# Attention phase: row-max path moved to a TensorE transpose, score steps regrouped from eight to six, fewer DMAs for the q/k stacks and the max rows, and slot orders rewritten

A Trainium2 kernel in raw Bass, reviewed for correctness before it was run.

## The reference

~~~python
import numpy as np
import jax
import jax.numpy as jnp
def _softmax(x, axis=-1):
    return jax.nn.softmax(x, axis=axis)
def _gelu(x):
    return jax.nn.gelu(x, approximate=True)
def _silu(x):
    return jax.nn.silu(x)
def _sigmoid(x):
    return jax.nn.sigmoid(x)
def _layernorm(x, axis=-1, eps=1e-05):
    m = jnp.mean(x, axis=axis, keepdims=True)
    v = jnp.var(x, axis=axis, keepdims=True)
    return (x - m) / jnp.sqrt(v + eps)
def _scatter_add(tgt, idx, src, axis=0):
    return tgt.at[idx].add(src)
def _segment_sum(src, seg, n):
    return jax.ops.segment_sum(src, seg, n)
kernel_name = 'mk_seq_preln_d1_jaxref_r8_418462'
def setup_inputs(seed: int=0):
    np.random.seed(seed)
    _w = jnp.asarray
    def _L0_attn_setup():
        import jax, jax.numpy as jnp
        import numpy as np
        key = jax.random.key(seed)
        k1, k2, k3 = jax.random.split(key, 3)
        B, S, D, N = (2, 256, 128, 16)
        H = D // N
        x = jax.random.normal(k1, (B, S, D), dtype=jnp.float32)
        W_qkv = jax.random.normal(k2, (N, D, 3 * H), dtype=jnp.float32) / np.sqrt(D).astype(np.float32)
        W_out = jax.random.normal(k3, (N, H, D), dtype=jnp.float32) / np.sqrt(D).astype(np.float32)
        return {'x': x, 'W_qkv': W_qkv, 'W_out': W_out}
    _L0_attn_in = _L0_attn_setup()
    def _L0_ffn_setup():
        import jax, jax.numpy as jnp
        import numpy as np
        E, K = (8, 2)
        B, S, H, F = (2, 256, 128, 512)
        EPS = 1e-12
        def _expert_ffn(xf, Wi_e, bi_e, Wg_e, bg_e, Wo_e, bo_e, g_e, b_e):
            h = jax.nn.gelu(xf @ Wi_e + bi_e, approximate=False) * jax.nn.sigmoid(xf @ Wg_e + bg_e)
            r = xf + (h @ Wo_e + bo_e)
            mu = jnp.mean(r, axis=-1, keepdims=True)
            var = jnp.mean(jnp.square(r - mu), axis=-1, keepdims=True)
            return (r - mu) * jax.lax.rsqrt(var + EPS) * g_e + b_e
        key = jax.random.key(seed)
        ks = jax.random.split(key, 8)
        s = 0.02
        return {'x': jax.random.normal(ks[0], (B, S, H), jnp.float32), 'Wr': jax.random.normal(ks[1], (H, E), jnp.float32) * s, 'br': jnp.zeros((E,), jnp.float32), 'Wi': jax.random.normal(ks[2], (E, H, F), jnp.float32) * s, 'bi': jnp.zeros((E, F), jnp.float32), 'Wg': jax.random.normal(ks[3], (E, H, F), jnp.float32) * s, 'bg': jnp.zeros((E, F), jnp.float32), 'Wo': jax.random.normal(ks[4], (E, F, H), jnp.float32) * s, 'bo': jnp.zeros((E, H), jnp.float32), 'gamma': jnp.ones((E, H), jnp.float32), 'beta': jnp.zeros((E, H), jnp.float32)}
    _L0_ffn_in = _L0_ffn_setup()
    _d = {'L0_attn_x': _L0_attn_in['x'], 'L0_attn_W_qkv': _L0_attn_in['W_qkv'], 'L0_attn_W_out': _L0_attn_in['W_out'], 'L0_ffn_Wr': _L0_ffn_in['Wr'], 'L0_ffn_br': _L0_ffn_in['br'], 'L0_ffn_Wi': _L0_ffn_in['Wi'], 'L0_ffn_bi': _L0_ffn_in['bi'], 'L0_ffn_Wg': _L0_ffn_in['Wg'], 'L0_ffn_bg': _L0_ffn_in['bg'], 'L0_ffn_Wo': _L0_ffn_in['Wo'], 'L0_ffn_bo': _L0_ffn_in['bo'], 'L0_ffn_gamma': _L0_ffn_in['gamma'], 'L0_ffn_beta': _L0_ffn_in['beta']}
    _x0 = _d['L0_attn_x']
    _d['L0_attn_x'] = jax.random.normal(jax.random.fold_in(jax.random.key(seed), 1), (16, 512, 128), dtype=_x0.dtype)
    del _x0
    return _d
def reference(L0_attn_x, L0_attn_W_qkv, L0_attn_W_out, L0_ffn_Wr, L0_ffn_br, L0_ffn_Wi, L0_ffn_bi, L0_ffn_Wg, L0_ffn_bg, L0_ffn_Wo, L0_ffn_bo, L0_ffn_gamma, L0_ffn_beta):
    def _L0_attn_ref(x, W_qkv, W_out):
        import jax, jax.numpy as jnp
        import numpy as np
        B, S, D = x.shape
        head_dim = W_qkv.shape[-1] // 3
        qkv = jnp.einsum('bsd,ndh->bnsh', x, W_qkv)
        q, k, v = jnp.split(qkv, 3, axis=-1)
        scale = jnp.asarray(1.0 / np.sqrt(head_dim), dtype=x.dtype)
        attn = jnp.einsum('bnqh,bnkh->bnqk', q, k) * scale
        mask = jnp.asarray(-10000000000.0, dtype=x.dtype) * (1.0 - jnp.tril(jnp.ones((S, S), dtype=x.dtype)))
        attn = jax.nn.softmax(attn + mask, axis=-1)
        out = jnp.einsum('bnqk,bnkh->bnqh', attn, v)
        out = out.reshape(B, -1, S)
        return jnp.einsum('bds,nhd->bsd', out, W_out)
    def _L0_ffn_ref(x, Wr, br, Wi, bi, Wg, bg, Wo, bo, gamma, beta):
        import jax, jax.numpy as jnp
        import numpy as np
        E, K = (8, 2)
        B, S, H, F = (2, 256, 128, 512)
        EPS = 1e-12
        def _expert_ffn(xf, Wi_e, bi_e, Wg_e, bg_e, Wo_e, bo_e, g_e, b_e):
            h = jax.nn.gelu(xf @ Wi_e + bi_e, approximate=False) * jax.nn.sigmoid(xf @ Wg_e + bg_e)
            r = xf + (h @ Wo_e + bo_e)
            mu = jnp.mean(r, axis=-1, keepdims=True)
            var = jnp.mean(jnp.square(r - mu), axis=-1, keepdims=True)
            return (r - mu) * jax.lax.rsqrt(var + EPS) * g_e + b_e
        b, s, h = x.shape
        T = b * s
        xf = x.reshape(T, h)
        probs = jax.nn.softmax(xf @ Wr + br, axis=-1)
        topw, topi = jax.lax.top_k(probs, K)
        topw = topw / jnp.sum(topw, axis=-1, keepdims=True)
        c = jnp.zeros((T, E), x.dtype).at[jnp.arange(T)[:, None], topi].set(topw)
        y = jax.vmap(_expert_ffn, in_axes=(None, 0, 0, 0, 0, 0, 0, 0, 0))(xf, Wi, bi, Wg, bg, Wo, bo, gamma, beta)
        out = jnp.einsum('te,eth->th', c, y)
        return out.reshape(b, s, h)
    x = L0_attn_x
    x = x + _L0_attn_ref(_layernorm(x, axis=-1), L0_attn_W_qkv, L0_attn_W_out)
    x = x + _L0_ffn_ref(_layernorm(x, axis=-1), L0_ffn_Wr, L0_ffn_br, L0_ffn_Wi, L0_ffn_bi, L0_ffn_Wg, L0_ffn_bg, L0_ffn_Wo, L0_ffn_bo, L0_ffn_gamma, L0_ffn_beta)
    return x
_drawn_inputs = setup_inputs
def setup_inputs(seed=0):
    import zlib
    import numpy as np
    out = dict(_drawn_inputs(seed))
    spreads = {'L0_ffn_br': (0.0, 0.1),
     'L0_ffn_bi': (0.0, 0.8),
     'L0_ffn_bg': (0.0, 0.8),
     'L0_ffn_bo': (0.0, 0.34),
     'L0_ffn_gamma': (1.0, 0.2),
     'L0_ffn_beta': (0.0, 0.1)}
    factors = {'L0_ffn_Wi': 5.908, 'L0_ffn_Wg': 8.0, 'L0_ffn_Wo': 5.387}
    for name, (base, spread) in spreads.items():
        noise = np.random.default_rng([zlib.crc32(name.encode()), seed]).standard_normal(out[name].shape)
        drawn = base * np.exp(spread * noise) if base else spread * noise
        out[name] = jnp.asarray(drawn.astype(out[name].dtype))
    for name, factor in factors.items():
        out[name] = (out[name] * factor).astype(out[name].dtype)
    return out
~~~

## The kernel before

This version passed the check below.

Parts that the change does not touch are left out, as marked.

~~~python
import concourse.bass as bass
from concourse import mybir
from contextlib import ExitStack
def attention_and_routed_experts(nc, x, w_qkv, w_out, wr, br, wi, bi, wg, bg, wo, bo, gamma, beta, out,
                                 BATCHES=16):
    F32, F32R, BF16, I32 = mybir.dt.float32, mybir.dt.float32r, mybir.dt.bfloat16, mybir.dt.int32
    ALU, ACT, AX = mybir.AluOpType, mybir.ActivationFunctionType, mybir.AxisListType
    B, S, D = x.shape
    NH, _, HD3 = w_qkv.shape
    HD = HD3 // 3
    E, _, F = wi.shape
    P = 128
    NT = S // P
    G = 4
    NG = NH // G
    GROUPS_ALL = BATCHES * NG
    R = 32
    TERMS = 3
    C = TERMS + 1
    MROW = TERMS
    SCALE = float(HD) ** -0.5
    LN_EPS, EXPERT_EPS = 1e-5, 1e-12
    MASK = -1e10
    ctx = ExitStack()
    with ctx:
        part = ctx
        def sb(name, shape, dt=F32):
            return part.enter_context(nc.sbuf_tensor(name, shape, dt))
        def pb(name, shape, dt=F32):
            return part.enter_context(nc.psum_tensor(name, shape, dt))
        def sem(name):
            return ctx.enter_context(nc.semaphore(name))
        xn2_d = nc.dram_tensor("xn2_scratch", (BATCHES * S, D), F32).ap()
        q_d = nc.dram_tensor("q_scratch", (NH * HD, C, S), F32).ap()
        k_d = nc.dram_tensor("k_scratch", (NH * HD, C, S), F32).ap()
        max_d = nc.dram_tensor("max_scratch", (2, P, R), F32).ap()
        att_d = nc.dram_tensor("att_scratch", (2, 2, NH, S // HD, 4 * HD), F32).ap()
        ident = sb("ident", [P, P])
        ones_mat = sb("ones_mat", [P, P])
        identb = sb("identb", [P, P], BF16)
        maskneg = sb("maskneg", [P, P], BF16)
        wq = sb("wq", [P, P])
        wk = sb("wk", [P, P])
        wv = sb("wv", [P, P])
        wout = sb("wout", [P, D])
        wsum = sb("wsum", [P, NG, 2, HD])
        minus_half = sb("minus_half", [P, 2 * NT])
        wr_sb = sb("wr_sb", [P, E])
# ... lines 49 to 56 left out
        nmean = sb("nmean", [P, NT])
        xn = sb("xn", [P, NT, D])
        xnT = sb("xnT", [P, S])
        q_hi = sb("q_hi", [P, S], F32R)
        q_lo = sb("q_lo", [P, S], F32R)
        k_hi = sb("k_hi", [P, S], F32R)
        k_lo = sb("k_lo", [P, S], F32R)
        q_stack = sb("q_stack", [P, NG, S], F32R)
        k_pad = sb("k_pad", [P, NH, S], F32R)
        v_aug = sb("v_aug", [P, 2, NT, NH, R])
        neg_max = sb("neg_max", [P, 2, R], F32R)
        neg_maxT = sb("neg_maxT", [P, 2, R])
        PT_OFF = [0, 512, 1024, 896]
        PT_COLS = 1280
        probs = sb("probs", [P, 2, G, PT_COLS])
        o_t = sb("o_t", [P, S // R, R])
        r_den = sb("r_den", [P, 2, HD])
        r_scale = sb("r_scale", [P, 2, HD])
        o_n = sb("o_n", [P, 2, 2, HD, HD])
        att = sb("att", [P, NH, 4 * HD])
        stats2 = sb("stats2", [P, NT, 6])
# ... lines 78 to 81 left out
        xn2T = sb("xn2T", [P, S])
        sa = pb("sa", [P, 2, 2, S])
        st = pb("st", [P, 2, S])
        pv = pb("pv", [P, S])
# ... lines 86 to 94 left out
                                                        sem("ln2_done"))
        misc_written = sem("misc_written")
        xT_done, hi_done, lo_done, vaug_done = sem("xT_done"), sem("hi_done"), sem("lo_done"), sem("vaug_done")
        zT_done, logits_done = sem("zT_done"), sem("logits_done")
        qk_stored = sem("qk_stored")
        stacked = [sem(f"stacked{g}") for g in range(NG)]
        max_stored = sem("max_stored")
        max_landed = [sem(f"max_landed{g}") for g in range(NG)]
        sa_written, sa_read = sem("sa_written"), sem("sa_read")
        maxT_done = sem("maxT_done")
        st_written, exp_done, masked = sem("st_written"), sem("exp_done"), sem("masked")
        pv_written, pv_read = sem("pv_written"), sem("pv_read")
        rden_done, rscale_done, on_done = sem("rden_done"), sem("rscale_done"), sem("on_done")
        on_stored = [sem(f"on_stored{k}") for k in range(2)]
        att_loaded, x1_done, xn2_stored = sem("att_loaded"), sem("x1_done"), sem("xn2_stored")
        NA, NB_ = 2 * NT, 3 * G
        HEAD_OF = (2, 3, 0, 1)
        SLOT = {
            0: "mT SR A0 B0 PV0 B1 A1 B2 AR XL A2 B3 PV1 B4 A3 B5 V A4 B6 PV2 B7 A5 B8 PV3 B9 out A6 B10 OT RC A7 B11 ON",
            1: "mT SR A0 B0 PV0 B1 A1 B2 A2 B3 PV1 B4 A3 B5 A4 B6 PV2 B7 ln2 A5 B8 PV3 B9 rs2 A6 B10 OT RC A7 B11 zn ON",
            2: "mT SR A0 B0 PV0 B1 A1 B2 zT A2 B3 PV1 B4 A3 B5 ln A4 B6 PV2 B7 LG A5 B8 PV3 B9 rs1 A6 B10 LGa OT RC A7 B11 xn ON",
            3: "mT SR A0 B0 PV0 B1 A1 B2 xT A2 B3 PV1 B4 A3 B5 Q A4 B6 Ql PV2 B7 A5 B8 K PV3 B9 A6 B10 Kl ST OT RC A7 B11 ON",
        }
        AHEAD = {"SR": 4, "A": 3, "mT": 2, "B": 1, "PV": 0, "OT": 0, "RC": 0, "ON": 0}
        BATCH_OF = {"ln": 2, "rs1": 2, "xn": 2, "xT": 2, "Q": 2, "Ql": 2, "K": 2, "Kl": 2, "ST": 2, "V": 1, "XL": 0,
                    "AR": -1, "out": -1, "ln2": -1, "rs2": -1, "zn": -1, "zT": -1, "LG": -1, "LGa": -1}
        FIRST = "ln rs1 xn xT Q Ql K Kl ST SR0 SR1 SR2 SR3 V"
        LAST = "AR out ln2 rs2 zn zT LG LGa"
        def schedule():
            for token in FIRST.split():
                kind = token if token in BATCH_OF else token.rstrip("0123456789")
                yield kind, 0, int(token[len(kind):] or 0)
            for s in range(-3, GROUPS_ALL):
                for token in SLOT[s % NG].split():
                    kind = token if token in BATCH_OF else token.rstrip("0123456789")
                    if kind in AHEAD:
                        n = s + AHEAD[kind]
                        if 0 <= n < GROUPS_ALL and not (kind == "SR" and n < NG):
                            yield kind, int(token[len(kind):] or 0), n
                    else:
                        b = s // NG + BATCH_OF[kind]
                        if 0 <= b < BATCHES:
                            yield kind, 0, b
            for token in LAST.split():
                yield token, 0, BATCHES - 1
        ORDER = list(schedule())
        MISC_USERS = ("xT", "Q", "K", "V", "zT", "LG")
        MISC_ORDER = [(kind, n) for kind, _, n in ORDER if kind in MISC_USERS]
        def misc_use(kind, b):
            return MISC_ORDER.index((kind, b)) + 1
        block = attention.enter_context(nc.Block())
        @block.sync
        def _(sp):
            def load_row(b):
                sp.dma_start(x_row[:, :, :], x[b, :, :].rearrange("(i p) d -> p i d", p=P)).then_inc(x_loaded, 16)
            def stack(b):
                if b > 0:
                    for g in range(NG):
                        sp.wait_ge(stacked[g], 16 * (1 + G) * b)
                for half, (hi, lo, to, terms) in enumerate(((q_hi, q_lo, q_d, (0, 1, 0)), (k_hi, k_lo, k_d, (0, 0, 1)))):
                    sp.wait_ge(hi_done, 2 * b + half + 1)
                    sp.wait_ge(lo_done, 2 * b + half + 1)
                    for c in range(TERMS):
                        sp.dma_start(to[:, c, :], (hi, lo)[terms[c]][:, :].bitcast(F32)).then_inc(qk_stored, 16)
            def load_group(n):
                b, g = n // NG, n % NG
                sp.wait_ge(qk_stored, 16 * 2 * TERMS * (b + 1))
                if b > 0:
                    sp.wait_ge(st_written, NB_ * (n - NG + 1))
                sp.dma_start(q_stack[:, g, :].bitcast(F32), q_d.rearrange("m c s -> (m c) s")[P * g:P * g + P, :])\
                    .then_inc(stacked[g], 16)
                for j in range(G):
                    sp.dma_start(k_pad[R * j:R * j + R, G * g + j, :].bitcast(F32),
                                 k_d.rearrange("m c s -> (m c) s")[P * g + R * j:P * g + R * j + R, :])\
                        .then_inc(stacked[g], 16)
            load_row(0)
# ... lines 171 to 175 left out
            sp.dma_start(wr_sb[:, :], wr).then_inc(w_loaded, 16)
            sp.dma_start(br_bc[:, :], br.rearrange("(a e) -> a e", a=1).broadcast_to([P, E])).then_inc(w_loaded, 16)
            sp.wait_ge(consts, 2)
            for fill, to in ((q_lo, q_d), (k_lo, k_d)):
                sp.dma_start(to[:, MROW, :], fill[:, :].bitcast(F32)).then_inc(rows_filled, 16)
            sp.wait_ge(rows_filled, 32)
            for kind, _, n in ORDER:
                if kind == "ST":
                    stack(n)
                elif kind == "SR":
                    load_group(n)
                elif kind == "xT" and n + 1 < BATCHES:
                    sp.wait_ge(ln1_done, n + 1)
                    load_row(n + 1)
                elif kind == "XL":
                    sp.dma_start(x_all[:, n * NT:(n + 1) * NT, :],
                                 x[n, :, :].rearrange("(p t) d -> p t d", t=NT)).then_inc(x_all_loaded[n % 2], 16)
                elif kind == "mT":
                    g = n % NG
                    sp.wait_ge(maxT_done, n + 1)
                    if n >= 2:
                        sp.wait_ge(max_landed[(n - 2) % NG], 16 * G * ((n - 2) // NG + 1))
                    sp.dma_start(max_d[n % 2, :, :], neg_maxT[:, n % 2, :]).then_inc(max_stored, 16)
                    sp.wait_ge(max_stored, 16 * (n + 1))
                    by_u = max_d[n % 2, :, :].rearrange("(u m) r -> m u r", m=R)
                    for j in range(G):
                        sp.dma_start(q_stack[R * j + MROW:R * j + MROW + 1, g, :].bitcast(F32)
                                     .rearrange("p (i u r) -> p i u r", i=NT, r=R),
                                     by_u[NT * j:NT * j + NT, :, :].unsqueeze(0)).then_inc(max_landed[g], 16)
                elif kind == "ON":
                    b, g = n // NG, n % NG
                    sp.wait_ge(on_done, n + 1)
                    if g == 0 and b >= 2:
                        sp.wait_ge(att_loaded, 16 * 2 * (b - 1))
                    sp.dma_start(att_d[b % 2, :, G * g:G * g + G, :, :]
                                 .rearrange("mm j (r u) f -> (j r) mm (u f)", u=2),
                                 o_n[:, n % 2, :, :, :].rearrange("p mm h m -> p mm (h m)"))\
                        .then_inc(on_stored[n % 2], 16)
                elif kind == "AR":
                    for stored in on_stored:
                        sp.wait_ge(stored, 16 * 2 * (n + 1))
                    if n > 0:
                        sp.wait_ge(x1_done, n)
                    for mm in range(2):
                        sp.dma_start(att[64 * mm:64 * mm + 64, :, :],
                                     att_d[n % 2, mm, :, :, :].rearrange("n p f -> p n f")).then_inc(att_loaded, 16)
                elif kind == "zn":
                    rows = xn2_d.rearrange("(b i p) d -> b p i d", p=P, i=NT)
                    sp.wait_ge(ln2_done, n + 1)
# ... lines 225 to 227 left out
        def _(pool):
# ... lines 229 to 234 left out
            c_(pool.memset(minus_half[:, :], -0.5))
            c_(pool.memset(ident[:, :], 0.0))
            c_(pool.affine_select(out=ident[:, :], in_=ident[:, :], compare_op=ALU.not_equal, fill=1.0, base=0,
                                  pattern=[[-1, P]], channel_multiplier=1))
            c_(pool.memset(ones_mat[:, :], 1.0))
            c_(pool.tensor_copy(identb[:, :], ident[:, :]))
            c_(pool.memset(maskneg[:, :], 0.0))
            c_(pool.affine_select(out=maskneg[:, :], in_=maskneg[:, :], compare_op=ALU.is_ge, fill=MASK, base=0,
                                  pattern=[[-1, P]], channel_multiplier=1))
            pool.sem_inc(consts, 1)
# ... lines 245 to 254 left out
            for kind, k, n in ORDER:
                if kind == "rs1":
                    inverse_deviation(n, var1_done, rstd1_done, rstd)
                elif kind == "rs2":
                    inverse_deviation(n, var2_done, rstd2_done, rstd2)
                elif kind == "xn":
                    if n > 0:
                        pool.wait_ge(misc_written, misc_use("xT", n - 1))
                    pool.wait_ge(nmean1_done, n + 1)
                    normalise(n, xn, lambda i: x_row[:, i, :], rstd1_done, rstd, nmean, ln1_done)
                elif kind == "B":
                    third, j = k // G, HEAD_OF[k % G]
                    pool.wait_ge(exp_done, NB_ * n + k + 1)
                    off, w = ((PT_OFF[0], 1), (PT_OFF[1], 1), (PT_OFF[3], 2))[third]
                    blk = probs[:, n % 2, j, off:off + w * P].rearrange("p (a q) -> p a q", q=P)
                    pool.affine_select(out=blk, in_=blk, compare_op=ALU.is_ge, fill=0.0, base=0,
                                       pattern=[[0, w], [1, P]], channel_multiplier=-1).then_inc(masked, 1)
                elif kind == "ON":
                    g = n % NG
                    by_m = o_t[:, :, :].rearrange("p (m u) c -> p u c m", u=2)
                    pool.wait_ge(rden_done, n + 1)
# ... lines 276 to 280 left out
                    pool.tensor_tensor(o_n[:, n % 2, :, :, :], by_m[:, :, 0:HD, :],
                                       r_scale[:, :, :].unsqueeze(2).broadcast_to([P, 2, HD, HD]),
                                       ALU.mult).then_inc(on_done, 1)
                elif kind == "out":
# ... lines 285 to 287 left out
                    pool.tensor_tensor(rows, rows, att[:, :, :].rearrange("p n (t m) -> p t n m", m=HD),
                                       ALU.add).then_inc(x1_done, 1)
                elif kind == "zn":
                    if n > 0:
                        pool.wait_ge(xn2_stored, 16 * n)
                        pool.wait_ge(misc_written, misc_use("zT", n - 1))
                    pool.wait_ge(nmean2_done, n + 1)
                    normalise(n, xn2, lambda i: x_all[:, n * NT + i, :], rstd2_done, rstd2, nmean2, ln2_done)
        @block.tensor
        def _(pe):
            def misc_free(kind, b):
                at = misc_use(kind, b) - 1
                if at:
                    before, b_ = MISC_ORDER[at - 1]
                    done, count = {"xT": (xT_done, b_ + 1), "Q": (lo_done, 2 * b_ + 1), "K": (lo_done, 2 * b_ + 2),
                                   "V": (vaug_done, b_ + 1), "zT": (zT_done, b_ + 1),
                                   "LG": (logits_done, b_ + 1)}[before]
                    pe.wait_ge(done, count)
            def transposes(src):
                for i in range(NT):
                    last = nc.tensor.transpose(misc[:, i * P:(i + 1) * P], src(i), ident[:, :])
                last.then_inc(misc_written, 1)
            def a_step(n, s):
                i, pair, g = NT - 1 - s // 2, s % 2, n % NG
                if s == 0:
                    pe.wait_ge(stacked[g], 16 * (1 + G) * (n // NG + 1))
                if n > 0 or s >= 2:
                    pe.wait_ge(sa_read, NA * n + s - 1)
                width = max(2 * P, P * (i + 1))
                for h in range(2):
                    nc.tensor.matmul(sa[:, s % 2, h, 0:width], q_stack[:, g, i * P:(i + 1) * P],
                                     k_pad[:, G * g + 2 * pair + h, 0:width], start=True, stop=True)
                for h in range(2):
                    last = nc.tensor.matmul(sa[:, s % 2, h, i * P:(i + 1) * P], identb[:, :], maskneg[:, :],
                                            start=False, stop=True, skip_group_check=True)
                last.then_inc(sa_written, 1)
            def b_step(n, t):
                third, j, g = t // G, HEAD_OF[t % G], n % NG
                if t == 0:
                    pe.wait_ge(max_landed[g], 16 * G * (n // NG + 1))
                if n > 0 or t >= 2:
                    pe.wait_ge(exp_done, NB_ * n + t - 1)
                for kk, at, w in ([(0, 0, 512)], [(1, 0, 384)], [(3, 0, 256), (2, 256, 256)])[third]:
                    last = nc.tensor.matmul(st[:, t % 2, at:at + w], k_pad[:, G * g + j, kk * P:(kk + 1) * P],
                                            q_stack[:, g, S - w:S], start=True, stop=True)
                last.then_inc(st_written, 1)
            def pv_part(n, kk):
                b, g = n // NG, n % NG
                if kk < 3:
                    pe.wait_ge(masked, NB_ * n + G * (kk + 1))
                if kk == 0:
                    pe.wait_ge(vaug_done, b + 1)
                    pe.wait_ge(pv_read, n)
                for j in range(G):
                    w = S - kk * P
                    last = nc.tensor.matmul(pv[R * j:R * j + R, kk * P:S], v_aug[:, b % 2, kk, G * g + j, :],
                                            probs[:, n % 2, j, PT_OFF[kk]:PT_OFF[kk] + w],
                                            start=(kk == 0), stop=True, skip_group_check=True)
                if kk == NT - 1:
                    last.then_inc(pv_written, 1)
            pe.wait_ge(consts, 2)
            pe.wait_ge(w_loaded, 16 * 6)
            nc.tensor.matmul(st[:, 0, 0:D], ones_mat[:, :], wout[:, :], start=True, stop=True).then_inc(wsum_written, 1)
            pe.wait_ge(wsum_done, 1)
            for kind, k, n in ORDER:
                if kind == "A":
                    a_step(n, k)
                elif kind == "B":
                    b_step(n, k)
                elif kind == "PV":
                    pv_part(n, k)
                elif kind == "xT":
                    misc_free("xT", n)
                    pe.wait_ge(ln1_done, n + 1)
                    transposes(lambda i: xn[:, i, :])
                elif kind in ("Q", "K"):
                    misc_free(kind, n)
                    pe.wait_ge(xT_done, n + 1)
                    nc.tensor.matmul(misc[:, :], (wq if kind == "Q" else wk)[:, :], xnT[:, :],
                                     start=True, stop=True).then_inc(misc_written, 1)
                elif kind == "V":
                    misc_free("V", n)
                    for i in range(NT):
                        last = nc.tensor.matmul(misc[:, i * P:(i + 1) * P], xnT[:, i * P:(i + 1) * P], wv[:, :],
                                                start=True, stop=True)
                    last.then_inc(misc_written, 1)
                elif kind == "zT":
                    misc_free("zT", n)
                    pe.wait_ge(ln2_done, n + 1)
                    transposes(lambda i: xn2[:, i, :])
                elif kind == "LG":
                    misc_free("LG", n)
                    for i in range(NT):
                        last = nc.tensor.matmul(misc[:, i * E:(i + 1) * E], xn2T[:, i * P:(i + 1) * P],
                                                wr_sb[:, :], start=True, stop=True)
                    last.then_inc(misc_written, 1)
        @block.scalar
        def _(act):
            act.wait_ge(consts, 2)
            for kind, k, n in ORDER:
                if kind == "xT":
                    act.wait_ge(misc_written, misc_use("xT", n))
                    if n > 0:
                        act.wait_ge(misc_written, misc_use("V", n - 1))
                    nc.scalar.activation(xnT[:, :], misc[:, :], ACT.Copy).then_inc(xT_done, 1)
                elif kind in ("Q", "K"):
                    if kind == "Q" and n > 0:
                        act.wait_ge(qk_stored, 16 * 2 * TERMS * n)
                    act.wait_ge(misc_written, misc_use(kind, n))
                    dst, scale = (q_hi, SCALE) if kind == "Q" else (k_hi, 1.0)
                    nc.scalar.activation(dst[:, :], misc[:, :], ACT.Copy, scale=scale).then_inc(hi_done, 1)
                elif kind == "V":
                    act.wait_ge(misc_written, misc_use("V", n))
                    if n >= 2:
                        act.wait_ge(pv_written, NG * (n - 1))
                    nc.scalar.activation(v_aug[:, n % 2, :, :, 0:HD],
                                         misc[:, :].rearrange("p (i n h) -> p i n h", i=NT, h=HD),
                                         ACT.Copy).then_inc(vaug_done, 1)
                elif kind == "B":
                    third, j = k // G, HEAD_OF[k % G]
                    if k == 0 and n >= 2:
                        act.wait_ge(pv_written, n - 1)
                    act.wait_ge(st_written, NB_ * n + k + 1)
                    lo, w, at = ((0, 512, 0), (512, 384, 0), (896, 384, 128))[third]
                    nc.scalar.activation(probs[:, n % 2, j, lo:lo + w], st[:, k % 2, at:at + w],
                                         ACT.Exp).then_inc(exp_done, 1)
                elif kind == "zT":
                    act.wait_ge(misc_written, misc_use("zT", n))
                    nc.scalar.activation(xn2T[:, :], misc[:, :], ACT.Copy).then_inc(zT_done, 1)
        @block.vector
        def _(dve):
            V = nc.vector
# ... lines 420 to 425 left out
            def statistics(src, st_, mv_, rs_, nm_, nmean_done, var_done):
                for i in range(NT):
                    last = V.bn_stats(st_[:, i, :], src(i))
                link(last)
                for i in range(NT):
                    last = V.bn_aggr(mv_[:, i, :], st_[:, i, :])
                link(last)
                V.tensor_scalar(rs_[:, :], mv_[:, :, 1], LN_EPS, None, ALU.add).then_inc(var_done, 1)
                V.tensor_scalar(nm_[:, :], mv_[:, :, 0], -1.0, None, ALU.mult).then_inc(nmean_done, 1)
            V.memset(q_lo[:, :].bitcast(F32), 0.0)
            V.memset(k_lo[:, :].bitcast(F32), 1.0)
            V.memset(neg_max[:, :, :].bitcast(F32), 0.0)
            V.memset(k_pad[:, :, :].bitcast(F32), 0.0)
            V.memset(v_aug[:, :, :, :, :], 0.0).then_inc(v_zero, 1)
            dve.wait_ge(v_zero, 1)
            V.memset(v_aug[:, :, :, :, HD:HD + 1], 1.0).then_inc(consts, 1)
            dve.wait_ge(consts, 2)
            dve.wait_ge(wsum_written, 1)
            for j in range(G):
                rows = slice(R * j, R * j + R)
                src = st[rows, 0, 0:D].rearrange("p (g j m) -> p g j m", g=NG, j=G)[:, :, j, :]
                for mm in range(2):
                    last = V.tensor_copy(wsum[rows, :, mm, :], src)
            last.then_inc(wsum_done, 1)
            for kind, k, n in ORDER:
                if kind == "ln":
                    dve.wait_ge(x_loaded, 16 * (n + 1))
                    if n > 0:
                        dve.wait_ge(ln1_done, n)
                    statistics(lambda i: x_row[:, i, :], stats, mv, rstd, nmean, nmean1_done, var1_done)
                elif kind in ("Ql", "Kl"):
                    hi, lo, scale = (q_hi, q_lo, SCALE) if kind == "Ql" else (k_hi, k_lo, 1.0)
                    if n == 0:
                        dve.wait_ge(rows_filled, 32)
                    dve.wait_ge(hi_done, 2 * n + (1 if kind == "Ql" else 2))
                    V.scalar_tensor_tensor(lo[:, :], misc[:, :], scale, hi[:, :].bitcast(F32),
                                           ALU.mult, ALU.subtract).then_inc(lo_done, 1)
                elif kind == "A":
                    i, pair = NT - 1 - k // 2, k % 2
                    dve.wait_ge(sa_written, NA * n + k + 1)
                    V.tensor_reduce(neg_max[:, n % 2, 0:G * NT].rearrange("p (j i) -> p j i", i=NT)
                                    [:, 2 * pair:2 * pair + 2, i],
                                    sa[:, k % 2, :, 0:(i + 1) * P], AX.X, ALU.max, negate=True).then_inc(sa_read, 1)
                elif kind == "mT":
                    dve.wait_ge(sa_read, NA * (n + 1))
                    if n >= 2:
                        dve.wait_ge(max_stored, 16 * (n - 1))
                    V.transpose(neg_maxT[:, n % 2, :], neg_max[:, n % 2, :].bitcast(F32)).then_inc(maxT_done, 1)
                elif kind == "OT":
                    dve.wait_ge(pv_written, n + 1)
                    if n > 0:
                        dve.wait_ge(on_done, n)
                    V.transpose(o_t[:, :, :].rearrange("p m c -> p (m c)"), pv[:, :]).then_inc(pv_read, 1)
                elif kind == "RC":
                    dve.wait_ge(pv_read, n + 1)
                    if n > 0:
                        dve.wait_ge(rscale_done, n)
                    V.reciprocal(r_den[:, :, :], o_t[:, :, :].rearrange("p (m u) c -> p u c m", u=2)
                                 [:, :, HD, :]).then_inc(rden_done, 1)
                elif kind == "ln2":
                    dve.wait_ge(x1_done, n + 1)
                    if n > 0:
                        dve.wait_ge(ln2_done, n)
                    statistics(lambda i: x_all[:, n * NT + i, :], stats2, mv2, rstd2, nmean2, nmean2_done, var2_done)
                elif kind == "LGa":
                    dve.wait_ge(misc_written, misc_use("LG", n))
                    V.tensor_tensor(logits_all[:, n * NT:(n + 1) * NT, :],
                                    misc[:, 0:NT * E].rearrange("p (i e) -> p i e", i=NT),
                                    br_bc[:, :].unsqueeze(1).broadcast_to([P, NT, E]),
                                    ALU.add).then_inc(logits_done, 1)
        attention.close()
# ... lines 497 to 503 left out
        TT = BATCHES * NT
        NTOK = TT * P
        UNROLL = 8
        BR = 2 * P
        BLOCKS = -(-(TT + E - 1) // UNROLL) * UNROLL
        TILES = 2 * BLOCKS
        FC = F // P
        BIG = 2.0 * E
        OH, NOH = 4, 4
        y2_d = nc.dram_tensor("y2_scratch", (2 * NTOK + TILES * P, D), F32).ap()
# ... lines 514 to 540 left out
        stage = sb("stage", [P, 4, F])
        iota_i = sb("iota_i", [P, max(2 * TT, TILES, P)], I32)
        shifted = sb("shifted", [P, TT, E])
        ex = sb("ex", [P, TT, E])
# ... lines 545 to 594 left out
        def _(sp):
            for m, src in enumerate((bi, bg)):
                sp.dma_start(b_rows[m * E * FC:(m + 1) * E * FC, :], src.rearrange("e (c p) -> (e c) p", p=P))\
                    .then_inc(b_rows_loaded, 16)
            for k in range(2 * E):
# ... lines 600 to 603 left out
                if k == 3:
                    sp.wait_ge(bias_done, 1)
                    for c in range(3):
                        for m, src in enumerate((bo, gamma, beta)):
                            sp.dma_start(b_all[32 * c:32 * c + E, m * D:(m + 1) * D], src).then_inc(bias_loaded, 16)
            for e in range(E):
# ... lines 610 to 613 left out
        def _(pool):
            n = 0
            def c_(ins):
# ... lines 617 to 619 left out
                pool.wait_ge(r_const, n)
            def iota(dst, width, step, base_, mult):
                c_(pool.iota(iota_i[:, 0:width], pattern=[[step, width]], base=base_, channel_multiplier=mult))
                c_(pool.tensor_copy(dst, iota_i[:, 0:width]))
# ... lines 624 to 660 left out
        @block.scalar
        def _(act):
            act.wait_ge(shifted_done, 1)
            nc.scalar.activation(ex[:, :, :], shifted[:, :, :], ACT.Exp).then_inc(exp_ready, 1)
            def high_part(k):
                m, e = k // E, k % E
                act.wait_ge(stage_loaded[k % 4], 16 * (k // 4 + 1))
                nc.scalar.activation(w_hi[m][:, e * F:(e + 1) * F], stage[:, k % 4, :],
                                     ACT.Copy).then_inc(w_hi_done, 1)
# ... lines 670 to 672 left out
            with act.Fori(0, 2 * TT // (NOH * OH)) as t:
                for u in range(NOH):
                    act.wait_ge(onehot_done, NOH * t + (u + 1))
                    for j in range(OH):
                        last = nc.scalar.activation(one_v[:, u, j, :], one_s[:, u, j, :], ACT.Copy,
# ... lines 678 to 680 left out
        def _(pe):
# ... lines 682 to 687 left out
            nc.tensor.matmul(counts_ps[:, 0, :], upper[:, :], rhs, start=True, stop=True)
            nc.tensor.matmul(counts_ps[:, 1, :], onesb[:, :], rhs, start=True, stop=True).then_inc(counts_done, 1)
            pe.wait_ge(table_zero, 1)
            for u in range(NOH):
                nc.tensor.matmul(table_ps[:, :], one_r[:, 0, 0, :], one_v[:, 0, 0, :], start=(u == 0), stop=True,
                                 skip_group_check=True).then_inc(onehot_used, 1)
            with pe.Fori(0, 2 * TT // (NOH * OH)) as t:
                for u in range(NOH):
# ... lines 696 to 701 left out
        def _(dve):
            V = nc.vector
            n = 0
            def link(ins):
# ... lines 706 to 708 left out
                dve.wait_ge(r_chain, n)
            def over_e(ap):
                return ap.unsqueeze(2).broadcast_to([P, TT, E])
            ie = iota_e[:, :].unsqueeze(1).broadcast_to([P, TT, E])
# ... lines 713 to 798 left out
        NX, NR = 8, 4
        NY = 4
# ... lines 801 to 881 left out
        def _(pe):
# ... lines 883 to 890 left out
            def up_projections(s, u):
# ... lines 892 to 896 left out
                for bank in range(4):
                    m = bank % 2
                    if not before(s, 1):
                        pe.wait_ge(up_read, 4 * s + (bank - 3))
                    for half in range(2):
                        c = 2 * (bank // 2) + half
# ... lines 903 to 922 left out
            def gamma_beta(s, u):
# ... lines 924 to 926 left out
                nc.tensor.matmul(gb_ps[:, :], b_sel[:, bass.ds(e * P, P)], b_stack[:, D:3 * D],
                                 start=True, stop=True).then_inc(gb_written, 1)
            stages(pe, [(0, up_projections), (0, load_expert), (1, down), (-2, transpose_x), (2, gamma_beta)])
        @block.scalar
        def _(act):
            load_expert, expert_of = expert_registers(act, "act")
            def copy_weights(s, u):
                e = expert_of(u)
                if not before(s, 2):
                    act.wait_ge(up_written, 4 * s - 4)
                nc.scalar.activation(w_cur[:, u % 2, 0, :], w_hi[0][:, bass.ds(e * F, F)], ACT.Copy)
                nc.scalar.activation(w_cur[:, u % 2, 1, :], w_lo[0][:, bass.ds(e * F, F)],
                                     ACT.Copy).then_inc(wi_copied, 1)
            def activations(s, u):
                if not before(s, 2):
                    act.wait_ge(hid_done, 2 * s - 2)
                for bank in range(4):
                    m = bank % 2
                    act.wait_ge(up_written, 4 * s + (bank + 1))
                    for half in range(2):
                        c = 2 * (bank // 2) + half
# ... lines 948 to 954 left out
            def high_x(s, u):
                act.wait_ge(xt_written, s + 1)
                if not before(s, 2):
                    act.wait_ge(up_written, 4 * s - 4)
                nc.scalar.activation(xt_hi[:, u % 2, :], xt_ps[:, :], ACT.Copy).then_inc(xhi_done, 1)
            stages(act, [(-1, copy_weights), (0, activations), (-2, load_expert), (-2, high_x)])
        @block.vector
        def _(dve):
            V = nc.vector
# ... lines 964 to 971 left out
            def product(s, u):
                if not before(s, 2):
                    dve.wait_ge(y_written, s - 1)
                for half in range(2):
                    dve.wait_ge(up_read, 4 * s + (2 * half + 2))
                    c = slice(2 * half, 2 * half + 2)
                    V.scalar_tensor_tensor(hid[:, u % 2, c, :], gate[:, u % 2, c, :], 1.0, gelu[:, u % 2, c, :],
# ... lines 979 to 1031 left out
        GROUPS = TT // NT
# ... lines 1033 to 1039 left out
        @block2.scalar
        def _(act):
            out_v = out.rearrange("b (p t) d -> b p t d", t=NT)
            for g in range(GROUPS):
                act.wait_ge(comb_done, g + 1)
                act.dma_start(out_v[g, :, :, :], x_all[:, g * NT:(g + 1) * NT, :]).then_inc(out_stored, 16)
            act.wait_ge(out_stored, 16 * GROUPS)
        @block2.vector
        def _(dve):
# ... lines 1049 to 1059 left out
_INS = ["L0_attn_x", "L0_attn_W_qkv", "L0_attn_W_out", "L0_ffn_Wr", "L0_ffn_br", "L0_ffn_Wi", "L0_ffn_bi",
        "L0_ffn_Wg", "L0_ffn_bg", "L0_ffn_Wo", "L0_ffn_bo", "L0_ffn_gamma", "L0_ffn_beta"]
def kernel(**inputs):
# ... lines 1063 to 1068 left out
    for name in _INS:
        a = _np.ascontiguousarray(inputs[name])
        arrays[name] = a
        args.append(nc.dram_tensor(name, a.shape, _mybir.dt.from_np(a.dtype), kind="ExternalInput").ap())
    shape = arrays["L0_attn_x"].shape
    out = nc.dram_tensor("out", shape, _mybir.dt.float32, kind="ExternalOutput").ap()
# ... lines 1075 to 1078 left out
~~~

## The change

The change shortens the per-group critical path of the attention phase. Short causal row blocks (`i` = 1 and 0) now score all four heads in one step, with two heads sharing a PSUM bank, so each group needs six score/reduce steps instead of eight. The negated row maxima are transposed on TensorE into the unused last 128 columns of a score bank and copied out as sixteen rows. They are then stored in sequence order, so that one DMA writes all four max rows of `q_stack`. The q/k stacking uses a broadcast source to write both copies of the high part in one DMA, and store and reload of the maxima become separate schedule tokens so that SP waits less.

~~~diff
--- before.py
+++ after.py
@@ -32,9 +32,9 @@
             return ctx.enter_context(nc.semaphore(name))
         xn2_d = nc.dram_tensor("xn2_scratch", (BATCHES * S, D), F32).ap()
         q_d = nc.dram_tensor("q_scratch", (NH * HD, C, S), F32).ap()
         k_d = nc.dram_tensor("k_scratch", (NH * HD, C, S), F32).ap()
-        max_d = nc.dram_tensor("max_scratch", (2, P, R), F32).ap()
+        max_d = nc.dram_tensor("max_scratch", (2, G, S), F32).ap()
         att_d = nc.dram_tensor("att_scratch", (2, 2, NH, S // HD, 4 * HD), F32).ap()
         ident = sb("ident", [P, P])
         ones_mat = sb("ones_mat", [P, P])
         identb = sb("identb", [P, P], BF16)
@@ -63,10 +63,10 @@
         k_lo = sb("k_lo", [P, S], F32R)
         q_stack = sb("q_stack", [P, NG, S], F32R)
         k_pad = sb("k_pad", [P, NH, S], F32R)
         v_aug = sb("v_aug", [P, 2, NT, NH, R])
-        neg_max = sb("neg_max", [P, 2, R], F32R)
-        neg_maxT = sb("neg_maxT", [P, 2, R])
+        neg_max = sb("neg_max", [P, 2, G, NT], F32R)
+        neg_maxT = sb("neg_maxT", [G * NT, 2, P])
         PT_OFF = [0, 512, 1024, 896]
         PT_COLS = 1280
         probs = sb("probs", [P, 2, G, PT_COLS])
         o_t = sb("o_t", [P, S // R, R])
@@ -100,23 +100,24 @@
         stacked = [sem(f"stacked{g}") for g in range(NG)]
         max_stored = sem("max_stored")
         max_landed = [sem(f"max_landed{g}") for g in range(NG)]
         sa_written, sa_read = sem("sa_written"), sem("sa_read")
-        maxT_done = sem("maxT_done")
+        maxT_written, maxT_done = sem("maxT_written"), sem("maxT_done")
         st_written, exp_done, masked = sem("st_written"), sem("exp_done"), sem("masked")
         pv_written, pv_read = sem("pv_written"), sem("pv_read")
         rden_done, rscale_done, on_done = sem("rden_done"), sem("rscale_done"), sem("on_done")
         on_stored = [sem(f"on_stored{k}") for k in range(2)]
         att_loaded, x1_done, xn2_stored = sem("att_loaded"), sem("x1_done"), sem("xn2_stored")
-        NA, NB_ = 2 * NT, 3 * G
+        A_STEPS = ((3, (0, 1)), (3, (2, 3)), (2, (0, 1)), (2, (2, 3)), (1, (0, 1, 2, 3)), (0, (0, 1, 2, 3)))
+        NA, NB_ = len(A_STEPS), 3 * G
         HEAD_OF = (2, 3, 0, 1)
         SLOT = {
-            0: "mT SR A0 B0 PV0 B1 A1 B2 AR XL A2 B3 PV1 B4 A3 B5 V A4 B6 PV2 B7 A5 B8 PV3 B9 out A6 B10 OT RC A7 B11 ON",
-            1: "mT SR A0 B0 PV0 B1 A1 B2 A2 B3 PV1 B4 A3 B5 A4 B6 PV2 B7 ln2 A5 B8 PV3 B9 rs2 A6 B10 OT RC A7 B11 zn ON",
-            2: "mT SR A0 B0 PV0 B1 A1 B2 zT A2 B3 PV1 B4 A3 B5 ln A4 B6 PV2 B7 LG A5 B8 PV3 B9 rs1 A6 B10 LGa OT RC A7 B11 xn ON",
-            3: "mT SR A0 B0 PV0 B1 A1 B2 xT A2 B3 PV1 B4 A3 B5 Q A4 B6 Ql PV2 B7 A5 B8 K PV3 B9 A6 B10 Kl ST OT RC A7 B11 ON",
+            0: "SR A0 B0 PV0 B1 A1 B2 mT mE A2 B3 PV1 mW AR XL B4 A3 B5 V B6 A4 B7 PV2 B8 out A5 B9 PV3 B10 mR OT RC B11 ON",
+            1: "SR A0 B0 PV0 B1 A1 B2 mT mE A2 B3 PV1 mW B4 A3 B5 B6 A4 B7 PV2 ln2 B8 mR A5 B9 PV3 rs2 B10 OT RC B11 zn ON",
+            2: "SR A0 B0 PV0 B1 A1 B2 zT mT mE A2 B3 PV1 mW B4 A3 B5 ln B6 A4 B7 PV2 LG B8 mR A5 B9 PV3 rs1 B10 LGa OT RC B11 xn ON",
+            3: "SR A0 B0 PV0 B1 A1 B2 xT mT mE A2 B3 PV1 mW B4 A3 B5 Q B6 A4 Ql B7 PV2 B8 mR A5 B9 K PV3 B10 Kl ST OT RC B11 ON",
         }
-        AHEAD = {"SR": 4, "A": 3, "mT": 2, "B": 1, "PV": 0, "OT": 0, "RC": 0, "ON": 0}
+        AHEAD = {"SR": 4, "A": 3, "mT": 2, "mE": 2, "mW": 2, "mR": 2, "B": 1, "PV": 0, "OT": 0, "RC": 0, "ON": 0}
         BATCH_OF = {"ln": 2, "rs1": 2, "xn": 2, "xT": 2, "Q": 2, "Ql": 2, "K": 2, "Kl": 2, "ST": 2, "V": 1, "XL": 0,
                     "AR": -1, "out": -1, "ln2": -1, "rs2": -1, "zn": -1, "zT": -1, "LG": -1, "LGa": -1}
         FIRST = "ln rs1 xn xT Q Ql K Kl ST SR0 SR1 SR2 SR3 V"
         LAST = "AR out ln2 rs2 zn zT LG LGa"
@@ -150,16 +151,18 @@
             def stack(b):
                 if b > 0:
                     for g in range(NG):
                         sp.wait_ge(stacked[g], 16 * (1 + G) * b)
-                for half, (hi, lo, to, terms) in enumerate(((q_hi, q_lo, q_d, (0, 1, 0)), (k_hi, k_lo, k_d, (0, 0, 1)))):
+                for half, (hi, lo, to, hi_rows, lo_row) in enumerate(((q_hi, q_lo, q_d, slice(0, 3, 2), 1),
+                                                                      (k_hi, k_lo, k_d, slice(0, 2), 2))):
                     sp.wait_ge(hi_done, 2 * b + half + 1)
                     sp.wait_ge(lo_done, 2 * b + half + 1)
-                    for c in range(TERMS):
-                        sp.dma_start(to[:, c, :], (hi, lo)[terms[c]][:, :].bitcast(F32)).then_inc(qk_stored, 16)
+                    sp.dma_start(to[:, hi_rows, :], hi[:, :].bitcast(F32).unsqueeze(1).broadcast_to([P, 2, S]))\
+                        .then_inc(qk_stored, 16)
+                    sp.dma_start(to[:, lo_row, :], lo[:, :].bitcast(F32)).then_inc(qk_stored, 16)
             def load_group(n):
                 b, g = n // NG, n % NG
-                sp.wait_ge(qk_stored, 16 * 2 * TERMS * (b + 1))
+                sp.wait_ge(qk_stored, 16 * 4 * (b + 1))
                 if b > 0:
                     sp.wait_ge(st_written, NB_ * (n - NG + 1))
                 sp.dma_start(q_stack[:, g, :].bitcast(F32), q_d.rearrange("m c s -> (m c) s")[P * g:P * g + P, :])\
                     .then_inc(stacked[g], 16)
@@ -189,20 +192,18 @@
                     load_row(n + 1)
                 elif kind == "XL":
                     sp.dma_start(x_all[:, n * NT:(n + 1) * NT, :],
                                  x[n, :, :].rearrange("(p t) d -> p t d", t=NT)).then_inc(x_all_loaded[n % 2], 16)
-                elif kind == "mT":
-                    g = n % NG
+                elif kind == "mW":
                     sp.wait_ge(maxT_done, n + 1)
                     if n >= 2:
-                        sp.wait_ge(max_landed[(n - 2) % NG], 16 * G * ((n - 2) // NG + 1))
-                    sp.dma_start(max_d[n % 2, :, :], neg_maxT[:, n % 2, :]).then_inc(max_stored, 16)
+                        sp.wait_ge(max_landed[(n - 2) % NG], 16 * ((n - 2) // NG + 1))
+                    sp.dma_start(max_d[n % 2, :, :].rearrange("j (i q) -> (j i) q", i=NT), neg_maxT[:, n % 2, :])\
+                        .then_inc(max_stored, 16)
+                elif kind == "mR":
                     sp.wait_ge(max_stored, 16 * (n + 1))
-                    by_u = max_d[n % 2, :, :].rearrange("(u m) r -> m u r", m=R)
-                    for j in range(G):
-                        sp.dma_start(q_stack[R * j + MROW:R * j + MROW + 1, g, :].bitcast(F32)
-                                     .rearrange("p (i u r) -> p i u r", i=NT, r=R),
-                                     by_u[NT * j:NT * j + NT, :, :].unsqueeze(0)).then_inc(max_landed[g], 16)
+                    sp.dma_start(q_stack[MROW::R, n % NG, :].bitcast(F32), max_d[n % 2, :, :])\
+                        .then_inc(max_landed[n % NG], 16)
                 elif kind == "ON":
                     b, g = n // NG, n % NG
                     sp.wait_ge(on_done, n + 1)
                     if g == 0 and b >= 2:
@@ -307,25 +308,29 @@
                 for i in range(NT):
                     last = nc.tensor.transpose(misc[:, i * P:(i + 1) * P], src(i), ident[:, :])
                 last.then_inc(misc_written, 1)
             def a_step(n, s):
-                i, pair, g = NT - 1 - s // 2, s % 2, n % NG
+                (i, heads), g = A_STEPS[s], n % NG
                 if s == 0:
                     pe.wait_ge(stacked[g], 16 * (1 + G) * (n // NG + 1))
                 if n > 0 or s >= 2:
                     pe.wait_ge(sa_read, NA * n + s - 1)
                 width = max(2 * P, P * (i + 1))
-                for h in range(2):
-                    nc.tensor.matmul(sa[:, s % 2, h, 0:width], q_stack[:, g, i * P:(i + 1) * P],
-                                     k_pad[:, G * g + 2 * pair + h, 0:width], start=True, stop=True)
-                for h in range(2):
-                    last = nc.tensor.matmul(sa[:, s % 2, h, i * P:(i + 1) * P], identb[:, :], maskneg[:, :],
+                each = len(heads) // 2
+                for h, j in enumerate(heads):
+                    at = (h % each) * 2 * P
+                    nc.tensor.matmul(sa[:, s % 2, h // each, at:at + width], q_stack[:, g, i * P:(i + 1) * P],
+                                     k_pad[:, G * g + j, 0:width], start=True, stop=True)
+                for bank in range(2):
+                    diagonal = sa[:, s % 2, bank, :].rearrange("p (e k) -> p e k", e=each)[:, :, i * P:(i + 1) * P]
+                    last = nc.tensor.matmul(diagonal, identb[:, :],
+                                            maskneg[:, :].unsqueeze(1).broadcast_to([P, each, P]),
                                             start=False, stop=True, skip_group_check=True)
                 last.then_inc(sa_written, 1)
             def b_step(n, t):
                 third, j, g = t // G, HEAD_OF[t % G], n % NG
                 if t == 0:
-                    pe.wait_ge(max_landed[g], 16 * G * (n // NG + 1))
+                    pe.wait_ge(max_landed[g], 16 * (n // NG + 1))
                 if n > 0 or t >= 2:
                     pe.wait_ge(exp_done, NB_ * n + t - 1)
                 for kk, at, w in ([(0, 0, 512)], [(1, 0, 384)], [(3, 0, 256), (2, 256, 256)])[third]:
                     last = nc.tensor.matmul(st[:, t % 2, at:at + w], k_pad[:, G * g + j, kk * P:(kk + 1) * P],
@@ -355,8 +360,13 @@
                 elif kind == "B":
                     b_step(n, k)
                 elif kind == "PV":
                     pv_part(n, k)
+                elif kind == "mT":
+                    pe.wait_ge(sa_read, NA * (n + 1) + (1 if n + 1 < GROUPS_ALL else 0))
+                    nc.tensor.transpose(sa[0:G * NT, 0, 1, S - P:S],
+                                        neg_max[:, n % 2, :, :].bitcast(F32).rearrange("p j i -> p (j i)"),
+                                        ident[:, :]).then_inc(maxT_written, 1)
                 elif kind == "xT":
                     misc_free("xT", n)
                     pe.wait_ge(ln1_done, n + 1)
                     transposes(lambda i: xn[:, i, :])
@@ -391,9 +401,9 @@
                         act.wait_ge(misc_written, misc_use("V", n - 1))
                     nc.scalar.activation(xnT[:, :], misc[:, :], ACT.Copy).then_inc(xT_done, 1)
                 elif kind in ("Q", "K"):
                     if kind == "Q" and n > 0:
-                        act.wait_ge(qk_stored, 16 * 2 * TERMS * n)
+                        act.wait_ge(qk_stored, 16 * 4 * n)
                     act.wait_ge(misc_written, misc_use(kind, n))
                     dst, scale = (q_hi, SCALE) if kind == "Q" else (k_hi, 1.0)
                     nc.scalar.activation(dst[:, :], misc[:, :], ACT.Copy, scale=scale).then_inc(hi_done, 1)
                 elif kind == "V":
@@ -433,9 +443,8 @@
                 V.tensor_scalar(rs_[:, :], mv_[:, :, 1], LN_EPS, None, ALU.add).then_inc(var_done, 1)
                 V.tensor_scalar(nm_[:, :], mv_[:, :, 0], -1.0, None, ALU.mult).then_inc(nmean_done, 1)
             V.memset(q_lo[:, :].bitcast(F32), 0.0)
             V.memset(k_lo[:, :].bitcast(F32), 1.0)
-            V.memset(neg_max[:, :, :].bitcast(F32), 0.0)
             V.memset(k_pad[:, :, :].bitcast(F32), 0.0)
             V.memset(v_aug[:, :, :, :, :], 0.0).then_inc(v_zero, 1)
             dve.wait_ge(v_zero, 1)
             V.memset(v_aug[:, :, :, :, HD:HD + 1], 1.0).then_inc(consts, 1)
@@ -460,18 +469,20 @@
                     dve.wait_ge(hi_done, 2 * n + (1 if kind == "Ql" else 2))
                     V.scalar_tensor_tensor(lo[:, :], misc[:, :], scale, hi[:, :].bitcast(F32),
                                            ALU.mult, ALU.subtract).then_inc(lo_done, 1)
                 elif kind == "A":
-                    i, pair = NT - 1 - k // 2, k % 2
+                    i, heads = A_STEPS[k]
                     dve.wait_ge(sa_written, NA * n + k + 1)
-                    V.tensor_reduce(neg_max[:, n % 2, 0:G * NT].rearrange("p (j i) -> p j i", i=NT)
-                                    [:, 2 * pair:2 * pair + 2, i],
-                                    sa[:, k % 2, :, 0:(i + 1) * P], AX.X, ALU.max, negate=True).then_inc(sa_read, 1)
-                elif kind == "mT":
-                    dve.wait_ge(sa_read, NA * (n + 1))
+                    scores = sa[:, k % 2, :, :].rearrange("p b (e k) -> p (b e) k", e=len(heads) // 2)
+                    V.tensor_reduce(neg_max[:, n % 2, heads[0]:heads[-1] + 1, i], scores[:, :, 0:(i + 1) * P],
+                                    AX.X, ALU.max, negate=True).then_inc(sa_read, 1)
+                elif kind == "mE":
+                    dve.wait_ge(maxT_written, n + 1)
+                    if n + 1 < GROUPS_ALL:
+                        dve.wait_ge(sa_written, NA * (n + 1) + 3)
                     if n >= 2:
                         dve.wait_ge(max_stored, 16 * (n - 1))
-                    V.transpose(neg_maxT[:, n % 2, :], neg_max[:, n % 2, :].bitcast(F32)).then_inc(maxT_done, 1)
+                    V.tensor_copy(neg_maxT[:, n % 2, :], sa[0:G * NT, 0, 1, S - P:S]).then_inc(maxT_done, 1)
                 elif kind == "OT":
                     dve.wait_ge(pv_written, n + 1)
                     if n > 0:
                         dve.wait_ge(on_done, n)
~~~

## The check

The check is the build for the chip, then a run in the instruction-level simulator with its race detector on. The run must end, and the outputs must be finite and agree with the reference within bounds. The ways it can end:

A. it passes
B. a data race: two accesses to the same memory (SBUF, PSUM or DRAM) that nothing orders, a PSUM bank conflict among them
C. a semaphore race: a wait that different increments can meet, or an increment or clear that is not ordered with a wait and can change what the wait sees
D. deadlock or hang: instructions wait on each other for ever, whether the build finds the cycle, the simulator stops, or the run times out
E. NaN or inf turns up in an output or on the way
F. wrong values: finite, but they differ from the reference by more than the check allows
G. a read of memory that was never written or still holds another tile's data, or an access out of bounds
H. the build refuses the kernel: no space, an operand or instruction that the hardware rules do not allow, or a check of the builder such as low-precision accumulation
I. the chip stops the program with an error

## The review, before the run

**PSUM written bits in the four-head steps (least trust).** With `each = 2`, two matmuls with `start=True` land in one bank, at columns 0:256 and 256:512. By the Trainium skill's PSUM page, the second clears the written bits of the whole bank but keeps the data. The mask matmul (`start=False`) therefore overwrites the diagonal block of heads 0 and 2 and accumulates only for heads 1 and 3.
- For heads 0 and 2 at `i` = 0 and 1, the row max becomes max(0, earlier blocks), not the true max.
- That number is only the softmax shift. Row MROW of `q_stack` times the ones row of `k_pad` adds the same value to every key of a query, and the denominator comes from the same exponentials.
- Scores have a spread near 1 and extremes near 14, so exp stays near 1e6 at most. The real causal mask is Pool's `affine_select` after exp. The values survive.

**Transposed max in `sa[0:16, 0, 1, 384:512]`.**
- mT(n) follows A0 and A1 of n+1. It waits `sa_read >= NA*(n+1)+1`, so A0's reduce of that bank is over.
- A2(n+1) then writes columns 0:384 only (`width` = 384). It clears bits, not data. The V step already relies on reading earlier columns after a later `start=True`.
- mE waits `maxT_written` and `sa_written >= NA*(n+1)+3`, so A2 has left the bank before DVE reads it.
- The next writer of that bank, A4(n+1), waits `sa_read >= NA*(n+1)+3`. That is A2's reduce, which follows mE in DVE order. No bank conflict.
- For the last group there is no A(n+1), and both extra waits are dropped.

**Deadlock.** PE issues A2 straight after mT, and A2 needs only A0's reduce, which DVE runs before mE. mR(n) is in slot n-2 and B(n) in slot n-1. SP runs SR, mW, AR, XL, mR, ON; AR needs ON stores issued in the previous slot. Q, Ql, K, Kl and ST keep their order. No cycle found.

**Counts.**
- `NA` = 6 is even, so `s % 2` alternates across groups.
- `qk_stored` gets 4 DMAs per batch, and both waits use 16·4.
- `max_landed[g]` gets 16 per trip; the PE wait and the SP wait both use that.
- `max_stored`: mR(n) waits 16(n+1) before mW(n+1) issues, so only one store is in flight. DVE's 16(n-1) can only mean that the store of n-2 finished.

**Buffer reuse.**
- `neg_max[:, n%2]`: A(n+2) rewrites it after mE(n), which waited for the transpose.
- `neg_maxT`: guarded by `max_stored`.
- `max_d`: mW(n) waits for the landing of n-2.
- `q_stack` max rows: mR follows maxT_done → transpose → all A(n) reduces → `stacked`. The old B readers were awaited in `load_group`.

**Layouts.**
- `neg_max[q, j, i]` transposes to rows (j i). "j (i q) -> (j i) q" gives `max_d[j, i*128+q]`.
- `q_stack[MROW::R]` is partitions 3, 35, 67, 99: four rows of 512, one per head, stepped in dim 0 of a DMA, not of a compute operand.
- "p b (e k) -> p (b e) k" matches `h // each`, `h % each`, for both values of `each`.
- `slice(0, 3, 2)` with row 1 low, and `slice(0, 2)` with row 2 low, reproduce terms (0,1,0) and (0,0,1).

**Uninitialised reads.** The `neg_max` memset is gone, but the six steps fill all 16 columns. At `i` = 0 the width of 256 fills each half bank, and the reduce reads 0:128.

**Build.** The transpose is [128,16] to [16,128] in fp32. The mask matmul has a 3-D output and a step-0 moving operand, 256 columns within one bank. The stepped partition slice of the DMA is the only form a builder might object to.

Chances: A 80, B 5, C 1, D 2, E 1, F 4, G 1, H 5, I 1.
Forecast: A.

## The result

The version passed the check. It also gave the right result on a Trainium2 chip.

## Which parts matter

Each of these was run through the same check:

- the change without its part at lines 154 to 204 (from `for half, (hi, lo, to, terms) in enumerate(((q_hi, q_lo, q_d, (0, 1, 0`) of the kernel before: was refused by the build ("ValueError: Cannot solve for u in group ["u", "m"]. input_dims = [["u", "m"], ["r"]], input_shape = [4, 512], assignments = {"m": 32} /   line 1086, in kernel: attention_and_routed_experts(nc, *args, out) /   line 147, in attention_and_routed_experts: @block.sync")
- the change without its part at lines 311 to 321 (from `i, pair, g = NT - 1 - s // 2, s % 2, n % NG`) of the kernel before: passed the check
- the change without its part at lines 395 to 473 (from `act.wait_ge(qk_stored, 16 * 2 * TERMS * n)`) of the kernel before: was refused by the build ("IndexError: slice (Some(0), Some(16), None) for dimension 2 is out of range [0, 4] for [128, 2, 4, 4] /   line 1085, in kernel: attention_and_routed_experts(nc, *args, out) /   line 427, in attention_and_routed_experts: @block.vector")

## Why

The version holds because each reuse of the score bank is guarded by a semaphore wait, and because the one number the new grouping changes is only a softmax shift.

**The borrowed columns.** Each `sa[:, a, b, :]` is one 2 KiB bank. `sa`, `st` and `pv` together fill seven, and `misc` also spans 512 columns, so the transpose borrows `sa[0:G * NT, 0, 1, S - P:S]`. The sequence for group n is:
- `mT` waits `sa_read` at 6(n+1)+1, so the reduce of step 0 of group n+1 has left that bank.
- Step 2 of group n+1 writes columns 0:384 of the same bank (`width` = 384). Its `start=True` clears written bits and leaves the data in 384:512.
- `mE` waits for `maxT_written` and for `dve.wait_ge(sa_written, NA * (n + 1) + 3)`, so TensorE has finished step 2 before VectorE reads.
- Step 4 is the next writer there. It waits `sa_read` at 6(n+1)+3, which is step 2's reduce, and DVE runs that after `mE`.

Without the `sa_written` wait, TensorE could write the bank while VectorE reads it, in the same partitions. That is the bank collision of the Trainium skill's PSUM page. Not run.

**No cycle there.** In code order PE issues `mT`, then step 2. DVE runs step 0's reduce, step 1's reduce, then `mE`. Step 2 on PE waits only for step 0's reduce, which stands before `mE` on DVE, so `mE` never holds up what it waits for.

**Two heads in one bank.** In steps 4 and 5 the second `start=True` clears the bits of the first head's columns. By the written-bit rule, the mask matmul then overwrites the diagonal block of heads 0 and 2 and adds for heads 1 and 3. The maximum for heads 0 and 2 becomes max(0, earlier blocks). It enters the scores through row `MROW` times the ones row, equally for every key of a query, so the quotient does not change. The causal mask that counts is Pool's `affine_select` after the exponential.

**The run that decides the numerics.** With the old `a_step` and the rest new, PE scored block 1 in both of the last two steps and never block 0, while DVE read them as blocks 1 and 0 of four heads. Block 0's maxima came from other scores, and for block 1 heads 1 to 3 got other heads' or stale columns. That mix passed. So these maxima need only be finite and moderate. A slip that let a fully masked −1e10 row through would put +1e10 into the exponent and overflow. Not run.

**Stores and layout.** `mR` waits `max_stored` at 16(n+1) before the next `mW` can issue, so only one store is in flight. `mW` waits for the landing of n−2 before it reuses the `max_d` slot. `neg_max` is laid out (j, i), so its transpose stores as `max_d[j, i*128+q]`, and `MROW::R` picks partitions 3, 35, 67 and 99. The two refused builds show that the new shapes bind the parts together: the old `by_u` view cannot split [4, 512], and the old 0:16 slice does not fit [128, 2, 4, 4]. They say nothing about ordering.

**Not settled.** No run removes a single wait, so the need for each rests on reading. The actual maxima for heads 0 and 2 were not shown.

## On a chip

A chip run is shown and gave the right result, so little is left open for these inputs. Since the output barely depends on the maxima (the run with the old `a_step`), that agreement does not show that the chip's written bits gave the same maxima as the simulator's. This rests on that run, on the skill's PSUM page and on the code.

## The review in hindsight

The forecast was right. The step that decided it was following the written bits into the four-head steps, finding that the maxima of heads 0 and 2 change, and then asking what the maximum is used for: "That number is only the softmax shift." The run with the old `a_step` bears this out more strongly than the review claimed, since there even unrelated scores served as the shift.

The trace of the borrowed columns was also right, with the counts 6(n+1)+1 and 6(n+1)+3 and the order of `mE` before step 2's reduce.

Two places were thinner. "No cycle found" lists the orders on SP and the A2/`mE` pair but does not walk PE, ACT and DVE through a whole slot. The score extremes "near 14" were stated without working them out from the input scales, and the safety of the exponential rests on such a bound.

## What to carry to other kernels

When several matmuls with `start=True` share a PSUM bank and a later one accumulates, work out which columns still have their written bit: the last start clears the bits, not the data, of the whole bank in its quadrants and then sets those of its own columns. Then follow the changed number to its use, because a row maximum that only shifts a softmax can be wrong and, while it stays finite and moderate, the check may still pass. For the same reason, a pass is no evidence that such a number is right. When a result is parked in a spare part of a bank, check the waits against every other access to that bank, reads by another engine and writers of disjoint columns included.
